# A change to a kernel

A Trainium2 kernel in raw Bass. Each change is traced through the code before it is run; then its result is given, and at the end why.

## The inputs

From the reference program:

~~~python
kernel_name = 'mk_metaformer_d1_conv_nchw256_r2_0886f8'
~~~

The reference program's inputs, by name, type and shape:

~~~text
x: float32 [16, 128, 32, 32]
L0_conv_w_qkv: float32 [768, 128]
L0_conv_w_out: float32 [128, 256]
L0_conv_b_out: float32 [128]
L0_ffn_Wr: float32 [128, 8]
L0_ffn_br: float32 [8]
L0_ffn_W1: float32 [8, 128, 128]
L0_ffn_b1: float32 [8, 128]
L0_ffn_g1: float32 [8, 128]
L0_ffn_be1: float32 [8, 128]
L0_ffn_m1: float32 [8, 128]
L0_ffn_v1: float32 [8, 128]
L0_ffn_W2: float32 [8, 128, 128]
L0_ffn_b2: float32 [8, 128]
L0_ffn_g2: float32 [8, 128]
L0_ffn_be2: float32 [8, 128]
L0_ffn_m2: float32 [8, 128]
L0_ffn_v2: float32 [8, 128]
L0_ffn_Wo: float32 [8, 128, 128]
L0_ffn_bo: float32 [8, 128]
~~~

## The kernel

This version passes the check below. Parts that the changes do not touch are left out, as marked.

~~~python
from contextlib import ExitStack
import numpy as np
import concourse.bass as bass
from concourse import mybir
F32 = mybir.dt.float32
F32R = mybir.dt.float32r
ALU = mybir.AluOpType
ACT = mybir.ActivationFunctionType
AX = mybir.AxisListType
IMAGES, C, SIDE = 16, 128, 32
PIXELS = SIDE * SIDE
CHUNKS = PIXELS // 128
HEADS, HEAD_DIM = 8, 32
LATENT = HEADS * HEAD_DIM
EXPERTS, HIDDEN = 8, 128
BANK = 512
LN_C_EPS, LN_T_EPS, BN_EPS = 1e-6, 1e-5, 1e-3
G1, V1, B1, M1, BE1, G2, V2, B2, M2, BE2 = range(10)
S1, T1, S2 = range(3)
MINUS_HALF, BN_EPS_K, ONE_C = range(3)
CONSTANTS = {MINUS_HALF: -0.5, BN_EPS_K: BN_EPS, ONE_C: 1.0 / C}
TWO_MEAN, DIFFERENCE, SQUARES, BETWEEN, MINUS_MEAN, WITHIN, VARIANCE, RSTD, SHIFT = range(9)
def wait(engine, semaphore, count):
    if not isinstance(count, int) or count > 0:
        engine.wait_ge(semaphore, count)
def at(t, n):
    return isinstance(t, int) and t == n
def metaformer_kernel(nc, x, w_qkv, w_out, b_out, Wr, br, W1, W2, Wo, small, bo, ident_in, heads_in, out):
    SLOTS = IMAGES * EXPERTS
    L3_LAG = 3
    SPREAD = 2
    BRIDGED = 4
    x1_dram = nc.dram_tensor("x1_scratch", [IMAGES, C, PIXELS], F32, kind="Internal").ap()
    xn2_dram = nc.dram_tensor("xn2_scratch", [IMAGES, C, PIXELS], F32, kind="Internal").ap()
    route_dram = nc.dram_tensor("route_scratch", [EXPERTS, PIXELS], F32, kind="Internal").ap()
    with ExitStack() as ctx:
        def sb(name, shape, dt=F32):
            return ctx.enter_context(nc.sbuf_tensor(name, shape, dt))
        def sem(name):
            return ctx.enter_context(nc.semaphore(name))
        psum = ctx.enter_context(nc.psum_tensor("psum", [128, 8, BANK], F32))
        def banks(first, n):
            return psum[:, first:first + n, :].rearrange("p b n -> p (b n)")
        w_hi = sb("w_hi", [128, 3, EXPERTS, 128], F32R)
        w_lo = sb("w_lo", [128, 3, EXPERTS, 128], F32R)
        ident = sb("ident", [128, 128])
        t2 = sb("t2", [HIDDEN, EXPERTS])
        bo_sb = sb("bo_sb", [EXPERTS, C])
        wr_sb = sb("wr_sb", [C, EXPERTS])
        br_sb = sb("br_sb", [128, EXPERTS])
        feat = sb("feat", [128, CHUNKS, C])
        route_all = sb("route_all", [128, EXPERTS, PIXELS])
        def as_tokens(n):
            return route_all[:, n].rearrange("p (n c) -> p n c", n=CHUNKS)
# ... lines 55 to 62 left out
        w_raw = sb("w_raw", [128, 3, EXPERTS, 128])
# ... lines 64 to 71 left out
        const = sb("const", [128, len(CONSTANTS), CHUNKS])
        x_in = [route_all[:, p] for p in (6, 7)]
        x_res = [sb(f"x_res{p}", [C, PIXELS]) for p in range(2)]
        xnT = [as_tokens(n) for n in (4, 5)]
        xn_hi = [sb(f"xn_hi{p}", [C, PIXELS], F32R) for p in range(2)]
        xn_lo = [sb(f"xn_lo{p}", [C, PIXELS], F32R) for p in range(2)]
# ... lines 78 to 92 left out
        p_tok, p_chan, p_k, p_e, p_g = banks(0, 2), banks(2, 2), banks(4, 2), banks(6, 1), banks(7, 1)
# ... lines 94 to 101 left out
        const_set = sem("const_set")
        wT_done, wk_hi_done, wT_moved = sem("wT_done"), sem("wk_hi_done"), sem("wT_moved")
        bn_step, cols_done, bcast_done, scaled = sem("bn_step"), sem("cols_done"), sem("bcast_done"), sem("scaled")
        shift_done, w1_shifted, w_hi_done, w_split = sem("shift_done"), sem("w1_shifted"), sem("w_hi_done"), sem("w_split")
        k_done, ctx_done, tx_done, y_done = sem("k_done"), sem("ctx_done"), sem("tx_done"), sem("y_done")
        m_done, mx_done, e_done, g_done = sem("m_done"), sem("mx_done"), sem("e_done"), sem("g_done")
# ... lines 108 to 122 left out
        def rounds(engine, step):
            def valid(t):
                return dict(s=t + 2 < IMAGES, a=0 <= t + 1 < IMAGES, b=0 <= t < IMAGES, c=0 <= t - 1 < IMAGES,
                            f=0 <= t - 2 < IMAGES, d=0 <= t - 3 < IMAGES)
            for t in range(-2, 5):
                step(t, t % 2, **valid(t))
            with engine.Fori(0, (IMAGES - 8) // 2) as i:
                for t in (5, 6):
                    step(2 * i + t, t % 2, s=True, a=True, b=True, c=True, f=True, d=True)
            for t in range(IMAGES - 3, IMAGES):
                step(t, t % 2, **valid(t))
        def x1_tokens(image):
            return xT if at(image, IMAGES - 1) else x1T
        def norm1_split(image):
            return 5 if at(image, 0) else 0
        def norm2_split(image):
            return 5 if isinstance(image, int) and image >= IMAGES - 3 else 3
        def last_round(step, t):
            step(t, t % 2, s=False, a=False, b=False, c=t == IMAGES, f=t <= IMAGES + 1, d=True)
# ... lines 142 to 149 left out
        routeT = sb("routeT", [EXPERTS, PIXELS])
        bias_out = x1T[:].rearrange("p n c -> p (n c)")
        xs_in = [sb(f"xs_in{p}", [C, PIXELS]) for p in range(2)]
        xs_hi = [sb(f"xs_hi{p}", [C, PIXELS], F32R) for p in range(2)]
        xs_lo = [sb(f"xs_lo{p}", [C, PIXELS], F32R) for p in range(2)]
        h1_hi = [sb(f"h1_hi{p}", [HIDDEN, PIXELS], F32R) for p in range(2)]
        h1_lo = [sb(f"h1_lo{p}", [HIDDEN, PIXELS], F32R) for p in range(2)]
        h2 = [sb(f"h2_{p}", [HIDDEN, PIXELS]) for p in range(2)]
        h2w = [w_raw[:, p].rearrange("p e h -> p (e h)") for p in range(2)]
        h2_hi = [sb(f"h2_hi{p}", [HIDDEN, PIXELS], F32R) for p in range(2)]
        h2_lo = [sb(f"h2_lo{p}", [HIDDEN, PIXELS], F32R) for p in range(2)]
        y_out = sb("y_out", [C, PIXELS])
        feat_most = y_out
        z1, z2, y = [banks(4, 2), banks(6, 2)], banks(0, 2), banks(2, 2)
        xs_loaded = [sem(f"xs_loaded{p}") for p in range(2)]
        route_stored = sem("route_stored")
        route_loaded = [sem(f"route_loaded{e}") for e in range(EXPERTS)]
# ... lines 167 to 170 left out
        spread, spread_moved = sem("spread"), [sem(f"spread_moved{e}") for e in range(2)]
        bias_done, bias_moved, feat_most_moved = sem("bias_done"), sem("bias_moved"), sem("feat_most_moved")
        l1_done, l2_done, l3_done = sem("l1_done"), sem("l2_done"), sem("l3_done")
        h1_hi_done, h1_lo_done, h2_done = sem("h1_hi_done"), sem("h1_lo_done"), sem("h2_done")
        h2w_done, h2_hi_done, h2_lo_done = sem("h2w_done"), sem("h2_hi_done"), sem("h2_lo_done")
        y_out_moved, last_done = sem("y_out_moved"), sem("last_done")
        xs_hi_done, xs_lo_done, x1_biased, out_done = sem("xs_hi_done"), sem("xs_lo_done"), sem("x1_biased"), sem("out_done")
        def slots(engine, slot):
            period = 2 * EXPERTS
            first = L3_LAG + EXPERTS
            for s in range(BRIDGED, first):
                slot(s, s, s // EXPERTS)
            trips = (SLOTS - first) // period
            with engine.Fori(0, trips) as i:
                for k in range(first, first + period):
                    slot(period * i + k, k % period, 2 * i + k // EXPERTS)
            for s in range(first + trips * period, SLOTS + L3_LAG):
                slot(s, s % period, s // EXPERTS)
        def exists(s):
            return not isinstance(s, int) or 0 <= s < SLOTS
# ... lines 191 to 206 left out
            def step(t, p, s, a, b, c, f, d):
                q = 1 - p
                if not isinstance(t, int) or -1 <= t < IMAGES - 3:
                    sp.wait_ge(tx_done, t + 2)
                    sp.dma_start(x_in[q], x[t + 3]).then_inc(in_loaded[q], 16)
                if at(t, IMAGES - 2):
                    for r in range(2):
                        sp.wait_ge(xn2_stored[r], 16)
                        sp.dma_start(xs_in[r][:], xn2_dram[r]).then_inc(xs_loaded[r], 16)
                if b:
                    if not isinstance(t, int) or t >= 2:
                        sp.wait_ge(x1t_done, t - 1)
                        sp.wait_ge(x1_stored[p], 8 * t - 8 * p)
                    sp.dma_start(x_res[p][:], x[t]).then_inc(res_loaded[p], 16)
                if d:
                    sp.wait_ge(xn2_moved, t - 2)
                    sp.dma_start(xn2_dram[t - 3], xn2[q][:]).then_inc(xn2_stored[q], 16)
                if c:
                    sp.wait_ge(x1_done, t)
                    sp.dma_start(x1_dram[t - 1], x_res[q][:]).then_inc(x1_stored[q], 16)
# ... lines 227 to 239 left out
            def load(b, p):
                sp.wait_ge(xs_lo_done, b - 1)
                sp.wait_ge(xs_hi_done, b - 1)
                sp.dma_start(xs_in[p][:], xn2_dram[b]).then_inc(xs_loaded[p], 16)
                sp.wait_ge(out_done, b - 1)
                sp.dma_start(out[b - 2], x_res[p][:]).then_inc(out_stored[p], 16)
                sp.wait_ge(out_stored[p], 8 * b - 8 * p)
                sp.dma_start(x_res[p][:], x1_dram[b]).then_inc(x1_loaded[p], 16)
# ... lines 248 to 260 left out
        def _(pe):
            pe.wait_ge(ident_loaded, 16)
            def step(t, p, s, a, b, c, f, d):
# ... lines 264 to 267 left out
                    shift_weights()
                if c:
                    pe.wait_ge(g_moved, t)
                    for j in range(2):
                        half = slice(128 * j, 128 * (j + 1))
                        mm = pe.matmul(p_g[:, 256 + 128 * j:256 + 128 * (j + 1)], wvT[:, half], gT[:, half], start=True, stop=True)
                    mm.then_inc(ctx_done, 1)
                if f:
                    pe.wait_ge(x1_done, t - 1)
# ... lines 277 to 296 left out
                if c:
                    pe.wait_ge(y_moved, t)
                    for j in range(2):
                        mm = pe.matmul(p_g[:, 256:384], wqkv_sb[:, j, :], y_sb[:, j, :], start=j == 0, stop=j == 1)
                    mm.then_inc(m_done, 1)
                if b:
                    turn_e(t, 0, 0)
                if s:
                    pe.wait_ge(in_loaded[p], 8 * t + (24 if p else 32))
                    if f:
                        pe.wait_ge(copy2_done, t - 1)
# ... lines 308 to 347 left out
            def spread_scales(dst, col):
                for e in range(EXPERTS):
                    mm = pe.transpose(dst[:, 128 * e:128 * (e + 1)], cols[:, col, e:e + 1].to_broadcast([128, 128]), ident[:])
                mm.then_inc(bcast_done, 1)
            def shift_weights():
                pe.wait_ge(scaled, 2)
                for e in range(EXPERTS):
                    pe.matmul(p_late[:, 128 * e:128 * (e + 1)], minus_mean[:], w_raw[:, 0, e, :], start=True, stop=False)
                    mm = pe.matmul(p_late[:, 128 * e:128 * (e + 1)], cols[:, T1, e:e + 1].to_broadcast([128, 128]), ident[:],
                                   start=False, stop=True)
                mm.then_inc(shift_done, 1)
            def turn(dst, chunk):
                return turn_part(dst, 128, chunk)
            def turn_part(dst, rows, chunk):
                for n in range(CHUNKS):
                    mm = pe.transpose(dst[0:rows, 128 * n:128 * (n + 1)], chunk(n), ident[:])
                return mm
            def k_half(t, p, j):
                half = slice(128 * j, 128 * (j + 1))
                if j == 0:
                    pe.wait_ge(xn_lo_done, t + 1)
                wait(pe, exp_done, 2 * t + j)
                for n in range(2):
                    px = slice(BANK * n, BANK * (n + 1))
                    for w, xs in ((wkT_hi, xn_hi), (wkT_lo, xn_hi), (wkT_hi, xn_lo)):
                        mm = pe.matmul(p_k[:, px], w[:, half], xs[p][:, px],
                                       start=w is wkT_hi and xs is xn_hi, stop=xs is xn_lo)
                    mm.then_inc(k_done, 1)
            def turn_e(t, j, h):
                if h == 0:
                    pe.wait_ge(exp_done, 2 * t + j + 1)
                if isinstance(t, int) and t == j == h == 0:
                    pe.wait_ge(w1_shifted, 1)
                wait(pe, e_moved, 4 * t + 2 * j + h)
                for n in range(4):
                    chunk = 4 * h + n
                    mm = pe.transpose(p_e[:, 128 * n:128 * (n + 1)], ek[j][:, 128 * chunk:128 * (chunk + 1)], ident[:])
                mm.then_inc(e_done, 1)
            def add_g(t, p, j, h):
                pe.wait_ge(e_moved, 4 * t + 2 * j + h + 1)
                for n in range(4):
                    chunk = 4 * h + n
                    mm = pe.matmul(p_g[:, 128 * j:128 * (j + 1)], xnT[p][:, chunk, :], ekT[j][:, chunk, :],
                                   start=chunk == 0, stop=chunk == CHUNKS - 1)
                if (j, h) == (1, 1):
                    mm.then_inc(g_done, 1)
            def layer(dst, which, e, hi, lo, first, last):
                for w, part in ((w_hi, hi), (w_lo, hi), (w_hi, lo)):
                    for n in range(2):
                        px = slice(BANK * n, BANK * (n + 1))
                        mm = pe.matmul(dst[:, px], w[:, which, e, :], part[:, px],
                                       start=first and w is w_hi and part is hi, stop=last and part is lo, skip_group_check=True)
                return mm
            def layer1(s, k, image):
                e, p = k % EXPERTS, k // EXPERTS
                if e == 0:
                    pe.wait_ge(xs_lo_done, image + 1)
                wait(pe, h1_lo_done, s - 1)
                layer(z1[k % 2], 0, e, xs_hi[p], xs_lo[p], True, True).then_inc(l1_done, 1)
            def layer2(s, k):
                pe.wait_ge(h1_lo_done, s + 1)
                wait(pe, h2_done, s)
                layer(z2, 1, k % EXPERTS, h1_hi[k % 2], h1_lo[k % 2], True, True).then_inc(l2_done, 1)
            def layer3(s, k, image):
                e, r = (k - L3_LAG) % EXPERTS, (k - L3_LAG) % 2
                pe.wait_ge(h2_lo_done, s - L3_LAG + 1)
                if e == 0:
                    wait(pe, y_out_moved, image)
                if isinstance(s, int) and s == SLOTS - 1 + L3_LAG:
                    for n in range(2):
                        px = slice(BANK * n, BANK * (n + 1))
                        for w, part in ((w_hi, h2_hi), (w_lo, h2_hi), (w_hi, h2_lo)):
                            mm = pe.matmul(y[:, px], w[:, 2, e, :], part[r][:, px], start=False, stop=part is h2_lo,
                                           skip_group_check=True)
                        mm.then_inc(l3_done, 1)
                else:
                    layer(y, 2, e, h2_hi[r], h2_lo[r], e == 0, e == EXPERTS - 1).then_inc(l3_done, 1)
# ... lines 425 to 439 left out
            for n in range(CHUNKS):
                mm = pe.matmul(z1[0][:, EXPERTS * n:EXPERTS * (n + 1)], featT[:, 128 * n:128 * (n + 1)], wr_sb[:], start=True, stop=True)
            mm.then_inc(logits_done, 1)
            layer1(3, 3, 0)
            pe.wait_ge(xn2_moved, IMAGES)
            pe.wait_ge(route_done, 1)
            turn_part(y, EXPERTS, lambda n: route[:, n, :]).then_inc(routeT_done, 1)
            turn(z1[0], lambda n: route[:, n, 0:1].to_broadcast([128, 128])).then_inc(spread, 1)
            pe.wait_ge(routeT_moved, 1)
            turn(y, lambda n: route[:, n, 1:2].to_broadcast([128, 128])).then_inc(spread, 1)
            pe.wait_ge(h2_done, 2)
            for n in range(2):
                mm = pe.matmul(z2[:, BANK * n:BANK * (n + 1)], bo_sb[:], routeT[:, BANK * n:BANK * (n + 1)], start=True, stop=True)
            mm.then_inc(bias_done, 1)
            pe.wait_ge(spread_moved[1], 1)
            layer3(3, 3, 0)
            pe.wait_ge(bias_moved, 1)
            layer2(2, 2)
            pe.wait_ge(spread_moved[0], 1)
            def slot(s, k, image):
                if exists(s):
                    layer1(s, k, image)
                if exists(s - 1):
                    layer2(s - 1, k - 1)
                if exists(s - L3_LAG):
                    layer3(s, k, image)
            slots(pe, slot)
        @block.scalar
        def _(act):
            def expert_weights_high(k):
                nc.scalar.copy(w_hi[:, k].rearrange("p e h -> p (e h)"),
                               w_raw[:, k].rearrange("p e h -> p (e h)")).then_inc(w_hi_done, 1)
            def step(t, p, s, a, b, c, f, d):
                q = 1 - p
                if at(t, -1):
                    act.wait_ge(expert_w, 6 * 16)
                    expert_weights_high(2)
                if at(t, 0):
                    act.wait_ge(scaled, 2)
                    expert_weights_high(1)
                if c:
                    act.wait_ge(g_done, t)
                    wait(act, ctx_done, t - 1)
                    nc.scalar.copy(gT[:], p_g[:, 0:LATENT]).then_inc(g_moved, 1)
                if b:
                    exp_half(t, p, 0)
                if at(t, 0):
                    act.wait_ge(w1_shifted, 1)
                    expert_weights_high(0)
                if f:
                    act.wait_ge(x1t_done, t - 1)
                    if x1_tokens(t - 2) is x1T:
                        wait(act, norm2_first, t - 2)
                        wait(act, norm2_last, t - 2)
                    else:
                        act.wait_ge(norm1_done, IMAGES)
                    nc.scalar.copy(x1_tokens(t - 2)[:], p_tok).then_inc(copy2_done, 1)
                if d:
                    act.wait_ge(xn2t_done, t - 2)
                    if not isinstance(t, int) or t >= 5:
                        act.wait_ge(xn2_stored[q], 8 * t - 24 - 8 * q)
                    nc.scalar.activation(xn2[q][:], p_chan, ACT.Copy, bias=1.0).then_inc(xn2_moved, 1)
                if c:
                    act.wait_ge(m_done, t)
                    wait(act, mx_done, t - 1)
                    nc.scalar.copy(mT_hi[:], p_g[:, 256:384]).then_inc(m_hi_done, 1)
                if b:
                    move_e(t, 0, 0)
                    exp_half(t, p, 1)
                if s:
                    act.wait_ge(tx_done, t + 3)
                    wait(act, norm1_done, t + 2)
                    if at(t, -1):
                        act.wait_ge(norm1_first, 1)
                    nc.scalar.copy(xT[:], p_tok).then_inc(copy1_done, 1)
                if at(t, -2):
                    act.wait_ge(wT_done, 1)
                    nc.scalar.copy(wkT_hi[:], p_chan[:, 0:LATENT]).then_inc(wk_hi_done, 1)
                if at(t, IMAGES - 1):
                    act.wait_ge(xs_loaded[0], 16)
                    nc.scalar.copy(xs_hi[0][:], xs_in[0][:]).then_inc(xs_hi_done, 1)
                if b:
                    move_e(t, 0, 1)
                    move_e(t, 1, 0)
                if a:
                    act.wait_ge(xnt_done, t + 2)
                    wait(act, mx_done, t)
                    nc.scalar.copy(xn_hi[q][:], p_chan).then_inc(xn_hi_done, 1)
                if b:
                    move_e(t, 1, 1)
            def move_e(t, j, h):
                act.wait_ge(e_done, 4 * t + 2 * j + h + 1)
                wait(act, g_done, t)
                nc.scalar.copy(ekT[j][:, 4 * h:4 * h + 4, :].rearrange("p n d -> p (n d)"), p_e).then_inc(e_moved, 1)
            def exp_half(t, p, j):
                act.wait_ge(negmax_done, 2 * t + j + 1)
                wait(act, e_done, 4 * t + 2 * j - 2)
                if j == 0:
                    wait(act, rsum_done, t - 1)
                nc.scalar.activation(ek[j], p_k, ACT.Exp, bias=negmax[:, j:j + 1],
                                     accum_out=sums[p][:, j:j + 1]).then_inc(exp_done, 1)
            def h1_high(s, k):
                r = k % 2
                act.wait_ge(l1_done, s + 1)
                wait(act, l2_done, s - 1)
                nc.scalar.activation(h1_hi[r][:], z1[r], ACT.Relu).then_inc(h1_hi_done, 1)
            def hidden2(s, k):
                r, e = k % 2, k % EXPERTS
                act.wait_ge(l2_done, s + 1)
                wait(act, h2w_done, s - 1)
                nc.scalar.activation(h2[r][:], z2, ACT.Relu, bias=t2[:, e:e + 1]).then_inc(h2_done, 1)
            def h2_high(s, k):
                r = k % 2
                act.wait_ge(h2w_done, s + 1)
                wait(act, l3_done, s - 1)
                nc.scalar.copy(h2_hi[r][:], h2w[r]).then_inc(h2_hi_done, 1)
            rounds(act, step)
            last_round(step, IMAGES)
            h1_high(0, 0)
            last_round(step, IMAGES + 1)
            h1_high(1, 1)
            hidden2(0, 0)
            act.wait_ge(turned, 1)
            nc.scalar.mul(feat_most[:], p_chan, 1.0 / IMAGES).then_inc(feat_most_moved, 1)
            h1_high(2, 2)
            act.wait_ge(feat_moved, 1)
            last_round(step, IMAGES + 2)
            hidden2(1, 1)
            act.wait_ge(step_done, 3)
            nc.scalar.activation(grown[:].rearrange("p n e -> p (n e)"), shifted[:].rearrange("p n e -> p (n e)"), ACT.Exp).then_inc(grown_done, 1)
            act.wait_ge(routeT_done, 1)
            nc.scalar.copy(routeT[:], y[0:EXPERTS, :]).then_inc(routeT_moved, 1)
            h2_high(0, 0)
            act.wait_ge(spread, 2)
            nc.scalar.copy(route_all[:, 1, :], y).then_inc(spread_moved[1], 1)
            act.wait_ge(bias_done, 1)
            nc.scalar.copy(bias_out, z2).then_inc(bias_moved, 1)
            nc.scalar.copy(route_all[:, 0, :], z1[0]).then_inc(spread_moved[0], 1)
            h1_high(3, 3)
            hidden2(2, 2)
            h2_high(1, 1)
            def slot(s, k, image):
                if k % EXPERTS == 3 and exists(s - EXPERTS):
                    act.wait_ge(l3_done, s - 3)
                    wait(act, out_done, image - 1)
                    nc.scalar.copy(y_out[:], y).then_inc(y_out_moved, 1)
                if exists(s):
                    h1_high(s, k)
                if exists(s - 1):
                    hidden2(s - 1, k - 1)
                if exists(s - 2):
                    h2_high(s - 2, k - 2)
                if k % EXPERTS == 4 and exists(s + EXPERTS):
                    p = 1 - k // EXPERTS
                    act.wait_ge(xs_loaded[p], 8 * image + (16 if p else 24))
                    wait(act, l1_done, s - 4)
                    nc.scalar.copy(xs_hi[p][:], xs_in[p][:]).then_inc(xs_hi_done, 1)
            slots(act, slot)
        @block.vector
        def _(dve):
            flat = [w_raw[:, k].rearrange("p e h -> p (e h)") for k in range(3)]
            def low_part(k, count):
                dve.wait_ge(w_hi_done, count)
                nc.vector.tensor_tensor(w_lo[:, k].rearrange("p e h -> p (e h)"), flat[k],
                                        w_hi[:, k].rearrange("p e h -> p (e h)").bitcast(F32), ALU.subtract).then_inc(w_split, 1)
            def step(t, p, s, a, b, c, f, d):
# ... lines 606 to 647 left out
                    ins.then_inc(y_moved, 1)
                if b:
                    head_max(t, 1)
                if f and not b:
                    halves(1, x1_tokens(t - 2), t - 2)
                if c:
                    dve.wait_ge(m_hi_done, t)
                    nc.vector.tensor_tensor(mT_lo[:], p_g[:, 256:384], mT_hi[:].bitcast(F32), ALU.subtract).then_inc(m_lo_done, 1)
                if f and b:
                    halves(1, x1_tokens(t - 2), t - 2)
# ... lines 658 to 674 left out
                    statistics(0, t + 2, LN_C_EPS)
                if at(t, 0):
                    low_part(0, 3)
                if at(t, -2):
                    dve.wait_ge(wk_hi_done, 1)
                    nc.vector.tensor_tensor(wkT_lo[:], p_chan[:, 0:LATENT], wkT_hi[:].bitcast(F32), ALU.subtract)
                    nc.vector.tensor_copy(wvT[:], p_chan[:, LATENT:2 * LATENT])
                    nc.vector.tensor_copy(woutT[:].rearrange("p j c -> p (j c)"), p_chan[:, BANK:BANK + LATENT]).then_inc(wT_moved, 1)
            def halves(k, tokens, image):
                dve.wait_ge((copy1_done, copy2_done)[k], image + 1)
                for n in range(CHUNKS):
                    ins = nc.vector.bn_stats(st[k][:, n, :], tokens[:, n, :])
                ins.then_inc(stats_done[k], 1)
            def statistics(k, image, eps):
                h, o = st[k], ln[k]
                dve.wait_ge(stats_done[k], image + 1)
                wait(dve, ln_done[k], image)
                nc.vector.tensor_tensor(o[:, TWO_MEAN], h[:, :, 1], h[:, :, 4], ALU.add)
                nc.vector.tensor_tensor(o[:, DIFFERENCE], h[:, :, 1], h[:, :, 4], ALU.subtract)
                nc.vector.tensor_tensor(o[:, SQUARES], h[:, :, 2], h[:, :, 5], ALU.add).then_inc(sums_done[k], 1)
                dve.wait_ge(sums_done[k], image + 1)
                nc.vector.scalar_tensor_tensor(out=o[:, BETWEEN], in0=o[:, DIFFERENCE], scalar=0.25, in1=o[:, DIFFERENCE],
                                               op0=ALU.mult, op1=ALU.mult)
                nc.vector.tensor_scalar(o[:, MINUS_MEAN], o[:, TWO_MEAN], -0.5, None, ALU.mult)
                nc.vector.tensor_scalar(o[:, WITHIN], o[:, SQUARES], 1.0 / C, eps, ALU.mult, ALU.add).then_inc(terms_done[k], 1)
                dve.wait_ge(terms_done[k], image + 1)
                nc.vector.tensor_tensor(o[:, VARIANCE], o[:, WITHIN], o[:, BETWEEN], ALU.add).then_inc(var_done[k], 1)
            def head_max(t, j):
                for n in range(2):
                    dve.wait_ge(k_done, 4 * t + 2 * j + n + 1)
                    nc.vector.tensor_reduce(rawmax[:, j, n:n + 1], p_k[:, BANK * n:BANK * (n + 1)], AX.X, ALU.max).then_inc(max_done, 1)
                dve.wait_ge(max_done, 4 * t + 2 * j + 2)
                wait(dve, exp_done, 2 * t + j - 1)
                nc.vector.tensor_scalar(negmax[:, j:j + 1], rawmax[:, j, 0:1], rawmax[:, j, 1:2], -1.0,
                                        ALU.max, ALU.mult).then_inc(negmax_done, 1)
            def h1_low(s, k):
                r = k % 2
                dve.wait_ge(h1_hi_done, s + 1)
                nc.vector.scalar_tensor_tensor(out=h1_lo[r][:], in0=z1[r], scalar=0.0, in1=h1_hi[r][:].bitcast(F32),
                                               op0=ALU.max, op1=ALU.subtract).then_inc(h1_lo_done, 1)
            def weigh(s, k):
                r, e = k % 2, k % EXPERTS
                dve.wait_ge(h2_done, s + 1)
                if isinstance(s, int) and s < EXPERTS:
                    dve.wait_ge(*((spread_moved[1], 1) if s == 1 else (route_loaded[s], 16)))
                wait(dve, h2_hi_done, s - 1)
                wait(dve, h2_lo_done, s - 1)
                nc.vector.tensor_tensor(h2w[r], h2[r][:], route_all[:, e, :], ALU.mult).then_inc(h2w_done, 1)
            def h2_low(s, k):
                r = k % 2
                dve.wait_ge(h2_hi_done, s + 1)
                nc.vector.tensor_tensor(h2_lo[r][:], h2w[r], h2_hi[r][:].bitcast(F32), ALU.subtract).then_inc(h2_lo_done, 1)
            rounds(dve, step)
            last_round(step, IMAGES)
            last_round(step, IMAGES + 1)
# ... lines 730 to 744 left out
            dve.wait_ge(grown_done, 1)
            nc.vector.tensor_reduce(total[:], grown[:], AX.X, ALU.add).then_inc(step_done, 1)
            dve.wait_ge(step_done, 4)
            nc.vector.reciprocal(share[:], total[:]).then_inc(step_done, 1)
            dve.wait_ge(step_done, 5)
            nc.vector.tensor_tensor(route[:], grown[:], share[:].unsqueeze(2).to_broadcast([128, CHUNKS, EXPERTS]),
                                    ALU.mult).then_inc(route_done, 1)
            dve.wait_ge(h2_done, 1)
            dve.wait_ge(spread, 1)
            nc.vector.tensor_tensor(h2w[0], h2[0][:], z1[0], ALU.mult).then_inc(h2w_done, 1)
            h2_low(0, 0)
            weigh(1, 1)
            h1_low(3, 3)
            weigh(2, 2)
            h2_low(1, 1)
            def slot(s, k, image):
                if exists(s):
                    h1_low(s, k)
                if exists(s - 1):
                    weigh(s - 1, k - 1)
                if exists(s - 2):
                    h2_low(s - 2, k - 2)
            slots(dve, slot)
            dve.wait_ge(x1_biased, IMAGES)
            for n in range(2):
                dve.wait_ge(l3_done, SLOTS + n)
                px = slice(BANK * n, BANK * (n + 1))
                nc.vector.tensor_tensor(x_res[1][:, px], y[:, px], x_res[1][:, px], ALU.add).then_inc(last_done, 1)
        @block.gpsimd
        def _(pool):
            nc.gpsimd.memset(minus_mean[:], -1.0 / 128).then_inc(const_set, 1)
            nc.gpsimd.memset(feat[:], 0.0).then_inc(const_set, 1)
            for k, value in CONSTANTS.items():
                nc.gpsimd.memset(const[:, k], value).then_inc(const_set, 1)
            pool.wait_ge(const_set, 2 + len(CONSTANTS))
            steps = [0]
            def bn(ins):
                steps[0] += 1
                ins.then_inc(bn_step, 1)
                pool.wait_ge(bn_step, steps[0])
            pool.wait_ge(small_loaded, 16)
            for k, (g, v, b, m, be, s) in enumerate(((G1, V1, B1, M1, BE1, S1), (G2, V2, B2, M2, BE2, S2))):
                bn(nc.gpsimd.tensor_tensor(bn_std[:, k], small_sb[:, v], const[:, BN_EPS_K], ALU.add))
# ... lines 788 to 793 left out
                    bn(nc.gpsimd.tensor_tensor(cols[:, T1], bn_std[:, k], const[:, ONE_C], ALU.mult))
                else:
                    nc.gpsimd.tensor_tensor(t2[:], bn_tmp[:, k], small_sb[:, be], ALU.add).then_inc(cols_done, 1)
            def statistics(k, image):
                o = ln[k]
                pool.wait_ge(var_done[k], image + 1)
                nc.gpsimd.tensor_tensor(o[:, RSTD], o[:, VARIANCE], const[:, MINUS_HALF], ALU.pow).then_inc(rstd_done[k], 1)
                pool.wait_ge(rstd_done[k], image + 1)
                nc.gpsimd.tensor_tensor(o[:, SHIFT], o[:, MINUS_MEAN], o[:, RSTD], ALU.mult).then_inc(ln_done[k], 1)
            def norm(k, dst, src, chunks, done):
                nc.gpsimd.tensor_tensor(ln_wait[:], const[:, ONE_C], const[:, ONE_C], ALU.add)
                for n in chunks:
                    ins = nc.gpsimd.tensor_scalar(dst[:, n, :], src[:, n, :], ln[k][:, RSTD, n:n + 1], ln[k][:, SHIFT, n:n + 1],
                                                  ALU.mult, ALU.add)
                ins.then_inc(done, 1)
            def split_low(b, p):
                pool.wait_ge(xs_hi_done, b + 1)
                nc.gpsimd.tensor_tensor(xs_lo[p][:], xs_in[p][:], xs_hi[p][:].bitcast(F32), ALU.subtract).then_inc(xs_lo_done, 1)
            def step(t, p, s, a, b, c, f, d):
                q = 1 - p
                if a:
                    pool.wait_ge(ln_done[0], t + 2)
                    wait(pool, g_done, t)
                    norm(0, xnT[q], xT, range(norm1_split(t + 1), CHUNKS), norm1_done)
                if d and (not isinstance(t, int) or t < IMAGES + 2):
                    pool.wait_ge(norm2_first, t - 2)
                    pool.wait_ge(norm2_last, t - 2)
                    wait(pool, feat_done, t - 3)
                    nc.gpsimd.tensor_tensor(feat[:], feat[:], xn2T[:], ALU.add).then_inc(feat_done, 1)
                if at(t, IMAGES - 1):
                    split_low(0, 0)
                if f:
                    statistics(1, t - 2)
                    pool.wait_ge(ln_done[1], t - 1)
                    wait(pool, xn2t_done, t - 2)
                    wait(pool, feat_done, t - 2)
                    norm(1, xn2T, x1_tokens(t - 2), range(norm2_split(t - 2), CHUNKS), norm2_last)
                if s:
                    wait(pool, norm1_done, t + 2)
                    statistics(0, t + 2)
            rounds(pool, step)
            def bias_x1(b, p):
                pool.wait_ge(x1_loaded[p], 8 * b + (8 if p else 16))
                nc.gpsimd.tensor_tensor(x_res[p][:], x_res[p][:], bias_out, ALU.add).then_inc(x1_biased, 1)
            def finish(b, p):
                pool.wait_ge(y_out_moved, b + 1)
                pool.wait_ge(x1_biased, b + 1)
                nc.gpsimd.tensor_tensor(x_res[p][:], y_out[:], x_res[p][:], ALU.add).then_inc(out_done, 1)
            for t in range(IMAGES, IMAGES + 3):
                last_round(step, t)
            pool.wait_ge(bias_moved, 1)
            bias_x1(0, 0)
            with pool.Fori(0, IMAGES // 2 - 1) as i:
                for p in (1, 0):
                    split_low(2 * i + (1 if p else 2), p)
                    finish(2 * i + (0 if p else 1), 1 - p)
                    bias_x1(2 * i + (1 if p else 2), p)
            split_low(IMAGES - 1, 1)
            finish(IMAGES - 2, 0)
            bias_x1(IMAGES - 1, 1)
def kernel(x, L0_conv_w_qkv, L0_conv_w_out, L0_conv_b_out, L0_ffn_Wr, L0_ffn_br, L0_ffn_W1, L0_ffn_b1, L0_ffn_g1,
           L0_ffn_be1, L0_ffn_m1, L0_ffn_v1, L0_ffn_W2, L0_ffn_b2, L0_ffn_g2, L0_ffn_be2, L0_ffn_m2, L0_ffn_v2,
           L0_ffn_Wo, L0_ffn_bo):
    import concourse.bacc as bacc
    from concourse.bass_utils import run_bass_kernel_spmd as run
    small = np.stack([np.asarray(a) for a in (
        L0_ffn_g1, L0_ffn_v1, L0_ffn_b1, L0_ffn_m1, L0_ffn_be1,
        L0_ffn_g2, L0_ffn_v2, L0_ffn_b2, L0_ffn_m2, L0_ffn_be2)]).transpose(2, 0, 1)
    arrays = {
        "x": np.asarray(x).reshape(IMAGES, C, PIXELS),
        "w_qkv": np.asarray(L0_conv_w_qkv),
        "w_out": np.asarray(L0_conv_w_out),
        "b_out": np.asarray(L0_conv_b_out).reshape(C, 1),
        "Wr": np.asarray(L0_ffn_Wr),
        "br": np.ascontiguousarray(np.broadcast_to(np.asarray(L0_ffn_br)[None, :], (128, EXPERTS))),
        "W1": np.asarray(L0_ffn_W1),
        "W2": np.asarray(L0_ffn_W2),
        "Wo": np.asarray(L0_ffn_Wo),
        "small": np.ascontiguousarray(small),
        "bo": np.asarray(L0_ffn_bo),
        "ident": np.eye(128, dtype=np.float32),
        "heads": np.kron(np.eye(128 // HEAD_DIM), np.ones((HEAD_DIM, HEAD_DIM))).astype(np.float32),
    }
    nc = bacc.Bacc("TRN2", target_bir_lowering=False, num_devices=1)
    arrays = {f"in_{name}": np.ascontiguousarray(a) for name, a in arrays.items()}
    args = [nc.dram_tensor(name, a.shape, F32, kind="ExternalInput").ap() for name, a in arrays.items()]
    out = nc.dram_tensor("out_0", [IMAGES, C, PIXELS], F32, kind="ExternalOutput").ap()
    metaformer_kernel(nc, *args, out)
    result = run(nc, [arrays], core_ids=[0]).results[0]["out_0"]
    return result.reshape(IMAGES, C, SIDE, SIDE)
~~~

## The check

Each version is built for the chip and then run in the instruction-level simulator with its race detector on. The run must end, and the outputs must be finite and agree with the reference within bounds. A version can fail by a data race, a semaphore race, a deadlock, NaN or inf, wrong values, a read of memory that it has not written, or a refusal by the build. The simulator fills memory that was never written with NaN and refuses most reads of bytes that still belong to an earlier tile. The race detector takes semaphore waits and drains, with what follows from them, as order. Queue order serves between TensorE's matmuls and transposes, except in the row-tile case below; on another engine it does not order a compute instruction's write after an earlier compute instruction's read, whatever the distance. It also counts as data races, when nothing orders them, two engines on one PSUM bank and 32-partition quadrant, reads included; two matmuls from different row tiles of one tiling mode into one bank and quadrant; and two Pool instructions in which different Q7 cores both read or both write the same 16 partitions, the cores being counted from each operand's start partition. A wait on an engine's compute instruction covers its earlier compute instructions. Most reads of SBUF or PSUM bytes last written under another tensor's name are refused, padding included.

## Change 1, to the kernel above

~~~diff
--- before.py
+++ after.py
@@ -17,8 +17,8 @@
 LN_C_EPS, LN_T_EPS, BN_EPS = 1e-6, 1e-5, 1e-3
 G1, V1, B1, M1, BE1, G2, V2, B2, M2, BE2 = range(10)
 S1, T1, S2 = range(3)
-MINUS_HALF, BN_EPS_K, ONE_C = range(3)
-CONSTANTS = {MINUS_HALF: -0.5, BN_EPS_K: BN_EPS, ONE_C: 1.0 / C}
+MINUS_HALF, BN_EPS_K, ONE_C, MINUS_ONE = range(4)
+CONSTANTS = {MINUS_HALF: -0.5, BN_EPS_K: BN_EPS, ONE_C: 1.0 / C, MINUS_ONE: -1.0}
 TWO_MEAN, DIFFERENCE, SQUARES, BETWEEN, MINUS_MEAN, WITHIN, VARIANCE, RSTD, SHIFT = range(9)
 def wait(engine, semaphore, count):
     if not isinstance(count, int) or count > 0:
@@ -27,7 +27,8 @@
     return isinstance(t, int) and t == n
 def metaformer_kernel(nc, x, w_qkv, w_out, b_out, Wr, br, W1, W2, Wo, small, bo, ident_in, heads_in, out):
     SLOTS = IMAGES * EXPERTS
-    L3_LAG = 3
+    L3_LAG = 4
+    RING = 4
     SPREAD = 2
     BRIDGED = 4
     x1_dram = nc.dram_tensor("x1_scratch", [IMAGES, C, PIXELS], F32, kind="Internal").ap()
@@ -45,7 +46,10 @@
         w_lo = sb("w_lo", [128, 3, EXPERTS, 128], F32R)
         ident = sb("ident", [128, 128])
         t2 = sb("t2", [HIDDEN, EXPERTS])
+        minus_t2 = sb("minus_t2", [HIDDEN, EXPERTS])
+        t2_diag = sb("t2_diag", [HIDDEN, EXPERTS, EXPERTS + 1])
         bo_sb = sb("bo_sb", [EXPERTS, C])
+        bo_full = sb("bo_full", [EXPERTS, C])
         wr_sb = sb("wr_sb", [C, EXPERTS])
         br_sb = sb("br_sb", [128, EXPERTS])
         feat = sb("feat", [128, CHUNKS, C])
@@ -154,12 +158,11 @@
         xs_lo = [sb(f"xs_lo{p}", [C, PIXELS], F32R) for p in range(2)]
         h1_hi = [sb(f"h1_hi{p}", [HIDDEN, PIXELS], F32R) for p in range(2)]
         h1_lo = [sb(f"h1_lo{p}", [HIDDEN, PIXELS], F32R) for p in range(2)]
-        h2 = [sb(f"h2_{p}", [HIDDEN, PIXELS]) for p in range(2)]
-        h2w = [w_raw[:, p].rearrange("p e h -> p (e h)") for p in range(2)]
-        h2_hi = [sb(f"h2_hi{p}", [HIDDEN, PIXELS], F32R) for p in range(2)]
-        h2_lo = [sb(f"h2_lo{p}", [HIDDEN, PIXELS], F32R) for p in range(2)]
-        y_out = sb("y_out", [C, PIXELS])
-        feat_most = y_out
+        z2_early = [sb(f"z2_early{p}", [HIDDEN, PIXELS]) for p in range(2)]
+        feat_most = sb("feat_most", [C, PIXELS])
+        h2w = [w_raw[:, p].rearrange("p e h -> p (e h)") for p in range(3)] + [feat_most[:]]
+        h2_hi = [sb(f"h2_hi{p}", [HIDDEN, PIXELS], F32R) for p in range(2)] + xn_hi
+        h2_lo = [sb(f"h2_lo{p}", [HIDDEN, PIXELS], F32R) for p in range(2)] + xn_lo
         z1, z2, y = [banks(4, 2), banks(6, 2)], banks(0, 2), banks(2, 2)
         xs_loaded = [sem(f"xs_loaded{p}") for p in range(2)]
         route_stored = sem("route_stored")
@@ -171,9 +174,10 @@
         spread, spread_moved = sem("spread"), [sem(f"spread_moved{e}") for e in range(2)]
         bias_done, bias_moved, feat_most_moved = sem("bias_done"), sem("bias_moved"), sem("feat_most_moved")
         l1_done, l2_done, l3_done = sem("l1_done"), sem("l2_done"), sem("l3_done")
-        h1_hi_done, h1_lo_done, h2_done = sem("h1_hi_done"), sem("h1_lo_done"), sem("h2_done")
+        h1_hi_done, h1_lo_done, z2_moved = sem("h1_hi_done"), sem("h1_lo_done"), sem("z2_moved")
+        t2_ready, wo_t2_done, bo_full_done = sem("t2_ready"), sem("wo_t2_done"), sem("bo_full_done")
         h2w_done, h2_hi_done, h2_lo_done = sem("h2w_done"), sem("h2_hi_done"), sem("h2_lo_done")
-        y_out_moved, last_done = sem("y_out_moved"), sem("last_done")
+        last_done = sem("last_done")
         xs_hi_done, xs_lo_done, x1_biased, out_done = sem("xs_hi_done"), sem("xs_lo_done"), sem("x1_biased"), sem("out_done")
         def slots(engine, slot):
             period = 2 * EXPERTS
@@ -301,6 +305,8 @@
                     mm.then_inc(m_done, 1)
                 if b:
                     turn_e(t, 0, 0)
+                if at(t, 0):
+                    shifts_through_wo()
                 if s:
                     pe.wait_ge(in_loaded[p], 8 * t + (24 if p else 32))
                     if f:
@@ -356,6 +362,12 @@
                     mm = pe.matmul(p_late[:, 128 * e:128 * (e + 1)], cols[:, T1, e:e + 1].to_broadcast([128, 128]), ident[:],
                                    start=False, stop=True)
                 mm.then_inc(shift_done, 1)
+            def shifts_through_wo():
+                pe.wait_ge(t2_ready, 1)
+                for e in range(EXPERTS):
+                    mm = pe.matmul(p_g[0:EXPERTS, 256:384], t2_diag[:].rearrange("p e f -> p (e f)")[:, 8 * e:8 * (e + 1)],
+                                   w_raw[:, 2, e, :], start=e == 0, stop=e == EXPERTS - 1)
+                mm.then_inc(wo_t2_done, 1)
             def turn(dst, chunk):
                 return turn_part(dst, 128, chunk)
             def turn_part(dst, rows, chunk):
@@ -385,6 +397,8 @@
                 mm.then_inc(e_done, 1)
             def add_g(t, p, j, h):
                 pe.wait_ge(e_moved, 4 * t + 2 * j + h + 1)
+                if isinstance(t, int) and t == j == h == 0:
+                    pe.wait_ge(bo_full_done, 1)
                 for n in range(4):
                     chunk = 4 * h + n
                     mm = pe.matmul(p_g[:, 128 * j:128 * (j + 1)], xnT[p][:, chunk, :], ekT[j][:, chunk, :],
@@ -406,13 +420,18 @@
                 layer(z1[k % 2], 0, e, xs_hi[p], xs_lo[p], True, True).then_inc(l1_done, 1)
             def layer2(s, k):
                 pe.wait_ge(h1_lo_done, s + 1)
-                wait(pe, h2_done, s)
+                if isinstance(s, int) and s <= 2:
+                    wait(pe, z2_moved, s)
+                else:
+                    pe.wait_ge(h2w_done, s)
                 layer(z2, 1, k % EXPERTS, h1_hi[k % 2], h1_lo[k % 2], True, True).then_inc(l2_done, 1)
             def layer3(s, k, image):
-                e, r = (k - L3_LAG) % EXPERTS, (k - L3_LAG) % 2
+                e, r = (k - L3_LAG) % EXPERTS, (k - L3_LAG) % RING
                 pe.wait_ge(h2_lo_done, s - L3_LAG + 1)
-                if e == 0:
-                    wait(pe, y_out_moved, image)
+                if isinstance(s, int) and s == L3_LAG:
+                    pe.wait_ge(bias_moved, 1)
+                elif e == 0:
+                    pe.wait_ge(out_done, image)
                 if isinstance(s, int) and s == SLOTS - 1 + L3_LAG:
                     for n in range(2):
                         px = slice(BANK * n, BANK * (n + 1))
@@ -445,16 +464,13 @@
             pe.wait_ge(route_done, 1)
             turn_part(y, EXPERTS, lambda n: route[:, n, :]).then_inc(routeT_done, 1)
             turn(z1[0], lambda n: route[:, n, 0:1].to_broadcast([128, 128])).then_inc(spread, 1)
+            layer2(2, 2)
             pe.wait_ge(routeT_moved, 1)
             turn(y, lambda n: route[:, n, 1:2].to_broadcast([128, 128])).then_inc(spread, 1)
-            pe.wait_ge(h2_done, 2)
+            pe.wait_ge(spread_moved[1], 1)
             for n in range(2):
-                mm = pe.matmul(z2[:, BANK * n:BANK * (n + 1)], bo_sb[:], routeT[:, BANK * n:BANK * (n + 1)], start=True, stop=True)
+                mm = pe.matmul(y[:, BANK * n:BANK * (n + 1)], bo_full[:], routeT[:, BANK * n:BANK * (n + 1)], start=True, stop=True)
             mm.then_inc(bias_done, 1)
-            pe.wait_ge(spread_moved[1], 1)
-            layer3(3, 3, 0)
-            pe.wait_ge(bias_moved, 1)
-            layer2(2, 2)
             pe.wait_ge(spread_moved[0], 1)
             def slot(s, k, image):
                 if exists(s):
@@ -543,50 +559,42 @@
                 act.wait_ge(l1_done, s + 1)
                 wait(act, l2_done, s - 1)
                 nc.scalar.activation(h1_hi[r][:], z1[r], ACT.Relu).then_inc(h1_hi_done, 1)
-            def hidden2(s, k):
-                r, e = k % 2, k % EXPERTS
+            def z2_out(s):
                 act.wait_ge(l2_done, s + 1)
-                wait(act, h2w_done, s - 1)
-                nc.scalar.activation(h2[r][:], z2, ACT.Relu, bias=t2[:, e:e + 1]).then_inc(h2_done, 1)
+                nc.scalar.copy(z2_early[s][:], z2).then_inc(z2_moved, 1)
             def h2_high(s, k):
-                r = k % 2
+                r = k % RING
                 act.wait_ge(h2w_done, s + 1)
-                wait(act, l3_done, s - 1)
+                wait(act, l3_done, s - RING + 1)
                 nc.scalar.copy(h2_hi[r][:], h2w[r]).then_inc(h2_hi_done, 1)
             rounds(act, step)
             last_round(step, IMAGES)
             h1_high(0, 0)
             last_round(step, IMAGES + 1)
             h1_high(1, 1)
-            hidden2(0, 0)
+            z2_out(0)
             act.wait_ge(turned, 1)
             nc.scalar.mul(feat_most[:], p_chan, 1.0 / IMAGES).then_inc(feat_most_moved, 1)
             h1_high(2, 2)
             act.wait_ge(feat_moved, 1)
             last_round(step, IMAGES + 2)
-            hidden2(1, 1)
+            z2_out(1)
             act.wait_ge(step_done, 3)
             nc.scalar.activation(grown[:].rearrange("p n e -> p (n e)"), shifted[:].rearrange("p n e -> p (n e)"), ACT.Exp).then_inc(grown_done, 1)
+            h1_high(3, 3)
             act.wait_ge(routeT_done, 1)
             nc.scalar.copy(routeT[:], y[0:EXPERTS, :]).then_inc(routeT_moved, 1)
-            h2_high(0, 0)
+            act.wait_ge(spread, 1)
+            nc.scalar.copy(route_all[:, 0, :], z1[0]).then_inc(spread_moved[0], 1)
             act.wait_ge(spread, 2)
             nc.scalar.copy(route_all[:, 1, :], y).then_inc(spread_moved[1], 1)
+            h2_high(0, 0)
             act.wait_ge(bias_done, 1)
-            nc.scalar.copy(bias_out, z2).then_inc(bias_moved, 1)
-            nc.scalar.copy(route_all[:, 0, :], z1[0]).then_inc(spread_moved[0], 1)
-            h1_high(3, 3)
-            hidden2(2, 2)
+            nc.scalar.copy(bias_out, y).then_inc(bias_moved, 1)
             h2_high(1, 1)
             def slot(s, k, image):
-                if k % EXPERTS == 3 and exists(s - EXPERTS):
-                    act.wait_ge(l3_done, s - 3)
-                    wait(act, out_done, image - 1)
-                    nc.scalar.copy(y_out[:], y).then_inc(y_out_moved, 1)
                 if exists(s):
                     h1_high(s, k)
-                if exists(s - 1):
-                    hidden2(s - 1, k - 1)
                 if exists(s - 2):
                     h2_high(s - 2, k - 2)
                 if k % EXPERTS == 4 and exists(s + EXPERTS):
@@ -648,6 +656,9 @@
                     ins.then_inc(y_moved, 1)
                 if b:
                     head_max(t, 1)
+                if at(t, 0):
+                    dve.wait_ge(wo_t2_done, 1)
+                    nc.vector.tensor_tensor(bo_full[:], p_g[0:EXPERTS, 256:384], bo_sb[:], ALU.add).then_inc(bo_full_done, 1)
                 if f and not b:
                     halves(1, x1_tokens(t - 2), t - 2)
                 if c:
@@ -713,17 +724,23 @@
                 nc.vector.scalar_tensor_tensor(out=h1_lo[r][:], in0=z1[r], scalar=0.0, in1=h1_hi[r][:].bitcast(F32),
                                                op0=ALU.max, op1=ALU.subtract).then_inc(h1_lo_done, 1)
             def weigh(s, k):
-                r, e = k % 2, k % EXPERTS
-                dve.wait_ge(h2_done, s + 1)
+                e = k % EXPERTS
+                z = z2
+                if isinstance(s, int) and s < 2:
+                    dve.wait_ge(z2_moved, s + 1)
+                    z = z2_early[s][:]
+                else:
+                    dve.wait_ge(l2_done, s + 1)
                 if isinstance(s, int) and s < EXPERTS:
-                    dve.wait_ge(*((spread_moved[1], 1) if s == 1 else (route_loaded[s], 16)))
-                wait(dve, h2_hi_done, s - 1)
-                wait(dve, h2_lo_done, s - 1)
-                nc.vector.tensor_tensor(h2w[r], h2[r][:], route_all[:, e, :], ALU.mult).then_inc(h2w_done, 1)
-            def h2_low(s, k):
-                r = k % 2
-                dve.wait_ge(h2_hi_done, s + 1)
-                nc.vector.tensor_tensor(h2_lo[r][:], h2w[r], h2_hi[r][:].bitcast(F32), ALU.subtract).then_inc(h2_lo_done, 1)
+                    dve.wait_ge(*((spread_moved[s], 1) if s < SPREAD else (route_loaded[s], 16)))
+                wait(dve, h2_hi_done, s - RING + 1)
+                wait(dve, h2_lo_done, s - RING + 1)
+                nc.vector.scalar_tensor_tensor(out=h2w[k % RING], in0=z, scalar=minus_t2[:, e:e + 1], in1=route_all[:, e, :],
+                                               op0=ALU.max, op1=ALU.mult).then_inc(h2w_done, 1)
+            def finish(b, p):
+                dve.wait_ge(l3_done, EXPERTS * (b + 1))
+                dve.wait_ge(x1_biased, b + 1)
+                nc.vector.tensor_tensor(x_res[p][:], y, x_res[p][:], ALU.add).then_inc(out_done, 1)
             rounds(dve, step)
             last_round(step, IMAGES)
             last_round(step, IMAGES + 1)
@@ -749,21 +766,17 @@
             dve.wait_ge(step_done, 5)
             nc.vector.tensor_tensor(route[:], grown[:], share[:].unsqueeze(2).to_broadcast([128, CHUNKS, EXPERTS]),
                                     ALU.mult).then_inc(route_done, 1)
-            dve.wait_ge(h2_done, 1)
-            dve.wait_ge(spread, 1)
-            nc.vector.tensor_tensor(h2w[0], h2[0][:], z1[0], ALU.mult).then_inc(h2w_done, 1)
-            h2_low(0, 0)
+            h1_low(3, 3)
+            weigh(0, 0)
             weigh(1, 1)
-            h1_low(3, 3)
             weigh(2, 2)
-            h2_low(1, 1)
             def slot(s, k, image):
+                if k % EXPERTS == L3_LAG and exists(s - EXPERTS):
+                    finish(image - 1, 1 - k // EXPERTS)
                 if exists(s):
                     h1_low(s, k)
                 if exists(s - 1):
                     weigh(s - 1, k - 1)
-                if exists(s - 2):
-                    h2_low(s - 2, k - 2)
             slots(dve, slot)
             dve.wait_ge(x1_biased, IMAGES)
             for n in range(2):
@@ -774,9 +787,10 @@
         def _(pool):
             nc.gpsimd.memset(minus_mean[:], -1.0 / 128).then_inc(const_set, 1)
             nc.gpsimd.memset(feat[:], 0.0).then_inc(const_set, 1)
+            nc.gpsimd.memset(t2_diag[:], 0.0).then_inc(const_set, 1)
             for k, value in CONSTANTS.items():
                 nc.gpsimd.memset(const[:, k], value).then_inc(const_set, 1)
-            pool.wait_ge(const_set, 2 + len(CONSTANTS))
+            pool.wait_ge(const_set, 3 + len(CONSTANTS))
             steps = [0]
             def bn(ins):
                 steps[0] += 1
@@ -794,6 +808,9 @@
                     bn(nc.gpsimd.tensor_tensor(cols[:, T1], bn_std[:, k], const[:, ONE_C], ALU.mult))
                 else:
                     nc.gpsimd.tensor_tensor(t2[:], bn_tmp[:, k], small_sb[:, be], ALU.add).then_inc(cols_done, 1)
+            pool.wait_ge(cols_done, 1)
+            nc.gpsimd.tensor_tensor(minus_t2[:], t2[:], const[:, MINUS_ONE], ALU.mult)
+            nc.gpsimd.tensor_copy(t2_diag[:, :, 0], t2[:]).then_inc(t2_ready, 1)
             def statistics(k, image):
                 o = ln[k]
                 pool.wait_ge(var_done[k], image + 1)
@@ -809,6 +826,10 @@
             def split_low(b, p):
                 pool.wait_ge(xs_hi_done, b + 1)
                 nc.gpsimd.tensor_tensor(xs_lo[p][:], xs_in[p][:], xs_hi[p][:].bitcast(F32), ALU.subtract).then_inc(xs_lo_done, 1)
+            def h2_low(s, k):
+                r = k % RING
+                pool.wait_ge(h2_hi_done, s + 1)
+                nc.gpsimd.tensor_tensor(h2_lo[r][:], h2w[r], h2_hi[r][:].bitcast(F32), ALU.subtract).then_inc(h2_lo_done, 1)
             def step(t, p, s, a, b, c, f, d):
                 q = 1 - p
                 if a:
@@ -835,22 +856,20 @@
             def bias_x1(b, p):
                 pool.wait_ge(x1_loaded[p], 8 * b + (8 if p else 16))
                 nc.gpsimd.tensor_tensor(x_res[p][:], x_res[p][:], bias_out, ALU.add).then_inc(x1_biased, 1)
-            def finish(b, p):
-                pool.wait_ge(y_out_moved, b + 1)
-                pool.wait_ge(x1_biased, b + 1)
-                nc.gpsimd.tensor_tensor(x_res[p][:], y_out[:], x_res[p][:], ALU.add).then_inc(out_done, 1)
             for t in range(IMAGES, IMAGES + 3):
                 last_round(step, t)
+            h2_low(0, 0)
+            h2_low(1, 1)
             pool.wait_ge(bias_moved, 1)
             bias_x1(0, 0)
-            with pool.Fori(0, IMAGES // 2 - 1) as i:
-                for p in (1, 0):
-                    split_low(2 * i + (1 if p else 2), p)
-                    finish(2 * i + (0 if p else 1), 1 - p)
-                    bias_x1(2 * i + (1 if p else 2), p)
-            split_low(IMAGES - 1, 1)
-            finish(IMAGES - 2, 0)
-            bias_x1(IMAGES - 1, 1)
+            def slot(s, k, image):
+                if exists(s - 2):
+                    h2_low(s - 2, k - 2)
+                if k % EXPERTS == 5 and exists(s + EXPERTS):
+                    split_low(image + 1, 1 - k // EXPERTS)
+                if k % EXPERTS == 1 and exists(s):
+                    bias_x1(image, k // EXPERTS)
+            slots(pool, slot)
 def kernel(x, L0_conv_w_qkv, L0_conv_w_out, L0_conv_b_out, L0_ffn_Wr, L0_ffn_br, L0_ffn_W1, L0_ffn_b1, L0_ffn_g1,
            L0_ffn_be1, L0_ffn_m1, L0_ffn_v1, L0_ffn_W2, L0_ffn_b2, L0_ffn_g2, L0_ffn_be2, L0_ffn_m2, L0_ffn_v2,
            L0_ffn_Wo, L0_ffn_bo):
~~~

### Trace

1. Hunks in order.
 - Constant MINUS_ONE is added. L3_LAG goes from 3 to 4, and RING is 4.
 - New tensors: `minus_t2`, `t2_diag` [128,8,9], `bo_full` [8,128].
 - `h2` and `y_out` go; `z2_early` x2 and a separate `feat_most` come. `h2w`, `h2_hi`, `h2_lo` become rings of four over `w_raw`, `feat_most`, `xn_hi`, `xn_lo`.
 - Semaphores: `z2_moved`, `t2_ready`, `wo_t2_done`, `bo_full_done` in; `h2_done`, `y_out_moved` out.
 - PE: `shifts_through_wo` into `p_g` (bank 7), a wait in `add_g`, new waits in `layer2`/`layer3`, bias matmul into `y` (banks 2-3).
 - ACT: `hidden2` becomes `z2_out` for slots 0 and 1.
 - DVE: `bo_full`, a fused `weigh`, `finish`. Pool: `t2_diag`, `h2_low`, a slot loop.

2. Algebra. relu(z+t)·r = max(z,-t)·r + t·r. The second term passes through Wo as sum_e r_e·(t2_e·Wo_e), so bo_full = bo + t2_e·Wo_e. `t2_diag[:, :, 0]` sits at flat 9e = 8e+e, hence column e of block `8*e:8*(e+1)`; e=7 gives 63, inside block 56..63. The other columns are zero from the memset. Output row e receives only expert e. Correct.

3. Pool setup. `const_set` gets minus_mean, feat, t2_diag and four constants: 7 = 3+4. `const` takes its size from `len(CONSTANTS)`, and [128,8] matches t2. `cols_done` 1 orders the read of t2. `minus_t2` carries no increment, but the following `t2_ready` covers it; PE waits `t2_ready`, DVE waits `wo_t2_done`. Ordered.

4. Is `w_raw[:, 2]` loaded when PE reads it at t=0? `turn_e(0,0,0)` waits `exp_done` 1; ACT earlier waited `expert_w` 96 at t=-1. The load is covered for `w_raw`. Is `bo_sb` loaded for DVE at t=0? Its DMA is in left-out lines, and no wait is added beside the new read. If it belongs to the six transfers of `expert_w`, or to an earlier awaited load, the same chain covers it. Unseen; this stays open.

5. Bank 7. The Wo group starts after `turn_e` waited `w1_shifted`, so `p_late` has been read wherever it lies. DVE reads `p_g[0:8]`, and `add_g(0,0,0)` waits `bo_full_done` before writing bank 7. `turn_e` writes bank 6. The c-branch matmuls start at t=1. No bank conflict is seen, and no other group is open in the quadrant.

6. Could the t=0 waits form a cycle? DVE waits `wo_t2_done` after `head_max(0,1)`; PE reaches it after `w1_shifted`. The DVE line for `w1_shifted` and PE's `k_half` placement are left out. ACT waits `w1_shifted` before `exp_half(0,·,1)`, which suits an early increment. Nothing printed forms a cycle.

7. Bridge. PE: layer1(3), route turns, layer2(2) with `z2_moved` 2 and `h1_lo_done` 3. ACT: z2_out(1), exp, h1_high(3) (`l1_done` 4, `l2_done` 2), routeT, route_all 0, route_all 1, h2_high(0), bias copy, h2_high(1). DVE: route, h1_low(3), weigh 0, 1, 2. weigh(0) needs `z2_moved` 1 and `spread_moved[0]`, both before h2_high(0) in ACT's queue. The bias matmul overwrites `y` only after `spread_moved[1]`; layer3 for s=4 waits `bias_moved` 1. PE reuses z1[0] after `spread_moved[0]`. The chain advances.

8. Loop indices. first = 12, trips = (128-12)//16 = 7, body 12..123, tail 124..131. Ring 4 divides 16. s=4: e=0, r=0, `h2_lo_done` 1. s=12: e=0, `out_done` 1. s=131: k=3, e=7, r=3, `h2_lo_done` 128, two increments, so `l3_done` ends at 129, matching `SLOTS + n`.

9. z2 reuse. layer2(3) waits `h2w_done` 3, so weigh(2) has read z2. In general layer2(s) waits s and weigh(s) waits `l2_done` s+1. layer2(1) and (2) wait `z2_moved` 1 and 2 for ACT's reads. These close both bank sharing and overwrites.

10. Rings. weigh(s) waits h2_hi and h2_lo at s-3, covering both readers of slot s-4. h2_high waits `l3_done` s-3, and layer3 waited h2_lo, so Pool's read is covered too. h2_low's write follows through `h2_hi_done`. First uses: xn_hi/xn_lo were last read by the matmuls that raise `mx_done`, reached from ACT through `bias_done`. `w_raw[:, 2]` was read by ACT and PE, seen by DVE through `w_hi_done` and `wo_t2_done`. `feat_most` is overwritten by weigh(3), behind the router chain; its reader is left out, but `feat_moved` and `logits_done` suggest it is in that chain.

11. finish. s=12: k=12, finish(0,0), `l3_done` 8, `x1_biased` 1. s=20: k=4, finish(1,1). s=124: finish(14,0). PE's next group waits `out_done`, so DVE alone touches banks 2-3. Does PE slot 12 block it? l3_done 8 comes from PE slot 11, which needs h2_low(7), at Pool slot 9. No cycle.

12. Pool. split_low at s=5 gives (1,1), last at s=117 gives (15,1). bias_x1 runs at s=9 for (1,1) and at s=121 for (15,1); s=129 does not exist. bias_x1(b) waits a load that follows `out_done` b-1, reached at DVE slot 8b-4. xs_lo reuse is covered by ACT's `l1_done` s-4, carried by `xs_hi_done`. SP's x_res reload waits the store.

13. Legality. The fused op has one PSUM input with SBUF scalar and in1; for slots 0-1 both tensors start at partition 0. Pool touches no PSUM, which the Trainium skill's PSUM page forbids. Net space growth is under 1 KiB.

14. Weighing. No printed fault was found. The riskiest new access is DVE reading `bo_sb` at t=0, whose load wait is unseen, then the unseen place of `w1_shifted`. In the steady loop the riskiest is the direct z2 read, closed by `pe.wait_ge(h2w_done, s)`. A pass is expected; a race on `bo_sb` would be the likeliest failure.

Verdict before the run: it passes the check (chance of passing: 81 in 100).

### Result

The version passed the check. It also gave the right result on a Trainium2 chip.

## Why change 1 passed

A near version failed with a data race:

~~~text
PsumBankConflict: PSUM bank conflict (core 0): DVE READ(psum) and the earlier PE WRITE(psum) both use PSUM bank 7, partitions 0-31, and nothing orders them: the earlier instruction is PE instruction #130 and engine DVE is only synchronized with PE instructions through #114.
Prior Instruction I-445 :  PE Matmult out=[dt.float32@psum_set+3712:[[4096, 128], [1, 128]]] in=[dt.float32@route_all_set+3968:[[8192, 128], [1, 128]], dt.float32@route_all_set+4992:[[8192, 128], [1, 128]]] start_tensor_calc=False stop_tensor_calc=True tile_size=(128, 128) tile_position=(0, 0)  update:S[g_done]++1
[cut]
~~~

From that version to this one:

~~~diff
--- before.py
+++ after.py
@@ -273,6 +273,4 @@
                 if c:
                     pe.wait_ge(g_moved, t)
-                    if at(t, 1):
-                        pe.wait_ge(bo_full_done, 1)
                     for j in range(2):
                         half = slice(128 * j, 128 * (j + 1))
@@ -400,4 +398,6 @@
             def add_g(t, p, j, h):
                 pe.wait_ge(e_moved, 4 * t + 2 * j + h + 1)
+                if isinstance(t, int) and t == j == h == 0:
+                    pe.wait_ge(bo_full_done, 1)
                 for n in range(4):
                     chunk = 4 * h + n
@@ -657,4 +657,7 @@
                 if b:
                     head_max(t, 1)
+                if at(t, 0):
+                    dve.wait_ge(wo_t2_done, 1)
+                    nc.vector.tensor_tensor(bo_full[:], p_g[0:EXPERTS, 256:384], bo_sb[:], ALU.add).then_inc(bo_full_done, 1)
                 if f and not b:
                     halves(1, x1_tokens(t - 2), t - 2)
@@ -684,6 +687,4 @@
                 if at(t, 0):
                     low_part(0, 3)
-                    dve.wait_ge(wo_t2_done, 1)
-                    nc.vector.tensor_tensor(bo_full[:], p_g[0:EXPERTS, 256:384], bo_sb[:], ALU.add).then_inc(bo_full_done, 1)
                 if at(t, -2):
                     dve.wait_ge(wk_hi_done, 1)
~~~

The place most easily broken is PSUM bank 7. The new DVE read `p_g[0:EXPERTS, 256:384]` uses partitions 0-31 of the bank into which `add_g` accumulates `p_g[:, 128 * j:128 * (j + 1)]`. The columns differ, but the rule is per bank and 32-partition quadrant, as the PSUM page and the check both say.

Two lines keep the engines apart. DVE waits `dve.wait_ge(wo_t2_done, 1)`, so PE's Wo group is complete. PE then waits `pe.wait_ge(bo_full_done, 1)` in `add_g` at t=j=h=0, before its first matmul of the image. That wait on the DVE instruction puts the read before every later bank-7 write.

In the near version the PE wait stood only under `if at(t, 1):`, before the ctx matmuls, so the whole t=0 `add_g` series ran without it. Its message names PE #130, a matmul carrying `g_done` with `stop_tensor_calc=True`: the last of `add_g(0,0,1,1)`. DVE was synchronized only through #114. The repair also moves the DVE addition earlier, to just after `head_max(t, 1)`; likely this keeps PE's wait from closing a cycle with DVE's later t=0 work (not run).

The trace in hindsight. The forecast was right, and step 5 decided it: it paired the DVE read of bank 7 with `add_g` and quoted the wait that orders them. Step 11's "DVE alone touches banks 2-3" holds for the time of `finish`, while PE's next group waits `out_done`; outside it PE writes `y` there. Step 13's "Net space growth is under 1 KiB" holds before padding: three [128, 1024] F32 tensors go (`h2` twice, `y_out`) and three come (`z2_early` twice, `feat_most`), and the small additions are 32 + 288 + 512 + 32 = 864 bytes per partition. No step of the trace is shown false by the printed code.

Steps 4, 6 and 10 rested on left-out lines: the `bo_sb` load, the place of `w1_shifted`, and the reader of `feat_most`. The pass settles all three for the simulator.

To carry over. When another engine is given a read of spare columns in a PSUM bank that PE accumulates into, check that PE waits for that read before its very next write to the bank and quadrant, not before a later group.
